# Handing over from the Mamba stage to the split FFN stage: where the product stores are waited for, and when the second tile's gates run

A Trainium2 kernel in raw Bass, reviewed for correctness before it was run.

## The reference

~~~python
import numpy as np
import jax
import jax.numpy as jnp
def _softmax(x, axis=-1):
    return jax.nn.softmax(x, axis=axis)
def _gelu(x):
    return jax.nn.gelu(x, approximate=True)
def _silu(x):
    return jax.nn.silu(x)
def _sigmoid(x):
    return jax.nn.sigmoid(x)
def _layernorm(x, axis=-1, eps=1e-05):
    m = jnp.mean(x, axis=axis, keepdims=True)
    v = jnp.var(x, axis=axis, keepdims=True)
    return (x - m) / jnp.sqrt(v + eps)
def _scatter_add(tgt, idx, src, axis=0):
    return tgt.at[idx].add(src)
def _segment_sum(src, seg, n):
    return jax.ops.segment_sum(src, seg, n)
kernel_name = 'mk_seq_postln_d1_jaxref_r4_5918de'
def setup_inputs(seed: int=0):
    np.random.seed(seed)
    _w = jnp.asarray
    def _L0_attn_setup():
        import jax, jax.numpy as jnp
        import numpy as np
        def _mamba_fwd(hidden_states, in_proj_w, conv_w, conv_b, x_proj_w, dt_proj_w, dt_proj_b, A_log, D_param, out_proj_w):
            Bsz, L, _ = hidden_states.shape
            d_inner = conv_w.shape[0]
            n = A_log.shape[1]
            r = dt_proj_w.shape[1]
            xz = jnp.einsum('bld,ed->ble', hidden_states, in_proj_w)
            x, z = (xz[..., :d_inner], xz[..., d_inner:])
            x_bdl = jnp.transpose(x, (0, 2, 1))
            kern = conv_w[:, None, :]
            xc = jax.lax.conv_general_dilated(x_bdl, kern, window_strides=(1,), padding=[(conv_w.shape[1] - 1, 0)], dimension_numbers=('NCH', 'OIH', 'NCH'), feature_group_count=d_inner)
            xc = xc + conv_b[None, :, None]
            xc = xc * jax.nn.sigmoid(xc)
            u = jnp.transpose(xc, (0, 2, 1))
            x_dbl = jnp.einsum('bld,ed->ble', u, x_proj_w)
            dt_lo = x_dbl[..., :r]
            B_ssm = x_dbl[..., r:r + n]
            C_ssm = x_dbl[..., r + n:]
            delta = jax.nn.softplus(jnp.einsum('blr,dr->bld', dt_lo, dt_proj_w) + dt_proj_b)
            A = -jnp.exp(A_log)
            def step(h, inp):
                d_t, u_t, b_t, c_t = inp
                dA = jnp.exp(d_t[..., None] * A)
                h = dA * h + (d_t * u_t)[..., None] * b_t[:, None, :]
                y_t = jnp.einsum('bdn,bn->bd', h, c_t)
                return (h, y_t)
            h0 = jnp.zeros((Bsz, d_inner, n), dtype=u.dtype)
            xs = (jnp.transpose(delta, (1, 0, 2)), jnp.transpose(u, (1, 0, 2)), jnp.transpose(B_ssm, (1, 0, 2)), jnp.transpose(C_ssm, (1, 0, 2)))
            _, ys = jax.lax.scan(step, h0, xs)
            y = jnp.transpose(ys, (1, 0, 2)) + u * D_param
            y = y * (z * jax.nn.sigmoid(z))
            return jnp.einsum('bld,ed->ble', y, out_proj_w)
        key = jax.random.key(seed)
        ks = jax.random.split(key, 10)
        B, L, D_MODEL = (2, 512, 256)
        D_INNER, N, W, R = (512, 16, 4, 64)
        s = 0.02
        return {'hidden_states': jax.random.normal(ks[0], (B, L, D_MODEL), jnp.float32), 'in_proj_w': jax.random.normal(ks[1], (2 * D_INNER, D_MODEL), jnp.float32) * s, 'conv_w': jax.random.normal(ks[2], (D_INNER, W), jnp.float32) * 0.2, 'conv_b': jax.random.normal(ks[3], (D_INNER,), jnp.float32) * 0.02, 'x_proj_w': jax.random.normal(ks[4], (R + 2 * N, D_INNER), jnp.float32) * s, 'dt_proj_w': jax.random.normal(ks[5], (D_INNER, R), jnp.float32) * R ** (-0.5), 'dt_proj_b': jnp.log(jnp.expm1(jnp.exp(jax.random.uniform(ks[6], (D_INNER,), jnp.float32, np.log(0.001), np.log(0.1)))) + 1e-20), 'A_log': jnp.log(jnp.broadcast_to(jnp.arange(1, N + 1, dtype=jnp.float32), (D_INNER, N))), 'D_param': jnp.ones((D_INNER,), jnp.float32), 'out_proj_w': jax.random.normal(ks[7], (D_MODEL, D_INNER), jnp.float32) * s}
    _L0_attn_in = _L0_attn_setup()
    def _L0_ffn_setup():
        import jax, jax.numpy as jnp
        import numpy as np
        D_IN, D_HID = (256, 1024)
        def _ternary(key, shape):
            return jax.random.randint(key, shape, -1, 2).astype(jnp.float32)
        def _tlin(x, w, s):
            return jnp.einsum('bsi,oi->bso', x, w) * s
        key = jax.random.key(seed)
        ks = jax.random.split(key, 12)
        inv = lambda fan: 1.0 / np.sqrt(fan).astype(np.float32)
        return {'x': jax.random.normal(ks[0], (4, 512, D_IN), dtype=jnp.float32), 'w1_w': _ternary(ks[1], (D_HID, D_IN)), 'w1_s': jax.random.uniform(ks[2], (D_HID,), dtype=jnp.float32) * inv(D_IN), 'w2_w': _ternary(ks[3], (D_HID, D_IN)), 'w2_s': jax.random.uniform(ks[4], (D_HID,), dtype=jnp.float32) * inv(D_IN), 'h1_w': _ternary(ks[5], (D_HID, D_HID)), 'h1_s': jax.random.uniform(ks[6], (D_HID,), dtype=jnp.float32) * inv(D_HID), 'h2_w': _ternary(ks[7], (D_HID, D_HID)), 'h2_s': jax.random.uniform(ks[8], (D_HID,), dtype=jnp.float32) * inv(D_HID), 'w3_w': _ternary(ks[9], (D_IN, D_HID)), 'w3_s': jax.random.uniform(ks[10], (D_IN,), dtype=jnp.float32) * inv(D_HID)}
    _L0_ffn_in = _L0_ffn_setup()
    _d = {'L0_attn_hidden_states': _L0_attn_in['hidden_states'], 'L0_attn_in_proj_w': _L0_attn_in['in_proj_w'], 'L0_attn_conv_w': _L0_attn_in['conv_w'], 'L0_attn_conv_b': _L0_attn_in['conv_b'], 'L0_attn_x_proj_w': _L0_attn_in['x_proj_w'], 'L0_attn_dt_proj_w': _L0_attn_in['dt_proj_w'], 'L0_attn_dt_proj_b': _L0_attn_in['dt_proj_b'], 'L0_attn_A_log': _L0_attn_in['A_log'], 'L0_attn_D_param': _L0_attn_in['D_param'], 'L0_attn_out_proj_w': _L0_attn_in['out_proj_w'], 'L0_ffn_w1_w': _L0_ffn_in['w1_w'], 'L0_ffn_w1_s': _L0_ffn_in['w1_s'], 'L0_ffn_w2_w': _L0_ffn_in['w2_w'], 'L0_ffn_w2_s': _L0_ffn_in['w2_s'], 'L0_ffn_h1_w': _L0_ffn_in['h1_w'], 'L0_ffn_h1_s': _L0_ffn_in['h1_s'], 'L0_ffn_h2_w': _L0_ffn_in['h2_w'], 'L0_ffn_h2_s': _L0_ffn_in['h2_s'], 'L0_ffn_w3_w': _L0_ffn_in['w3_w'], 'L0_ffn_w3_s': _L0_ffn_in['w3_s']}
    _x0 = _d['L0_attn_hidden_states']
    _d['L0_attn_hidden_states'] = jax.random.normal(jax.random.fold_in(jax.random.key(seed), 1), (4, 2048, 256), dtype=_x0.dtype)
    del _x0
    return _d
def reference(L0_attn_hidden_states, L0_attn_in_proj_w, L0_attn_conv_w, L0_attn_conv_b, L0_attn_x_proj_w, L0_attn_dt_proj_w, L0_attn_dt_proj_b, L0_attn_A_log, L0_attn_D_param, L0_attn_out_proj_w, L0_ffn_w1_w, L0_ffn_w1_s, L0_ffn_w2_w, L0_ffn_w2_s, L0_ffn_h1_w, L0_ffn_h1_s, L0_ffn_h2_w, L0_ffn_h2_s, L0_ffn_w3_w, L0_ffn_w3_s):
    def _L0_attn_ref(hidden_states, in_proj_w, conv_w, conv_b, x_proj_w, dt_proj_w, dt_proj_b, A_log, D_param, out_proj_w):
        import jax, jax.numpy as jnp
        import numpy as np
        def _mamba_fwd(hidden_states, in_proj_w, conv_w, conv_b, x_proj_w, dt_proj_w, dt_proj_b, A_log, D_param, out_proj_w):
            Bsz, L, _ = hidden_states.shape
            d_inner = conv_w.shape[0]
            n = A_log.shape[1]
            r = dt_proj_w.shape[1]
            xz = jnp.einsum('bld,ed->ble', hidden_states, in_proj_w)
            x, z = (xz[..., :d_inner], xz[..., d_inner:])
            x_bdl = jnp.transpose(x, (0, 2, 1))
            kern = conv_w[:, None, :]
            xc = jax.lax.conv_general_dilated(x_bdl, kern, window_strides=(1,), padding=[(conv_w.shape[1] - 1, 0)], dimension_numbers=('NCH', 'OIH', 'NCH'), feature_group_count=d_inner)
            xc = xc + conv_b[None, :, None]
            xc = xc * jax.nn.sigmoid(xc)
            u = jnp.transpose(xc, (0, 2, 1))
            x_dbl = jnp.einsum('bld,ed->ble', u, x_proj_w)
            dt_lo = x_dbl[..., :r]
            B_ssm = x_dbl[..., r:r + n]
            C_ssm = x_dbl[..., r + n:]
            delta = jax.nn.softplus(jnp.einsum('blr,dr->bld', dt_lo, dt_proj_w) + dt_proj_b)
            A = -jnp.exp(A_log)
            def step(h, inp):
                d_t, u_t, b_t, c_t = inp
                dA = jnp.exp(d_t[..., None] * A)
                h = dA * h + (d_t * u_t)[..., None] * b_t[:, None, :]
                y_t = jnp.einsum('bdn,bn->bd', h, c_t)
                return (h, y_t)
            h0 = jnp.zeros((Bsz, d_inner, n), dtype=u.dtype)
            xs = (jnp.transpose(delta, (1, 0, 2)), jnp.transpose(u, (1, 0, 2)), jnp.transpose(B_ssm, (1, 0, 2)), jnp.transpose(C_ssm, (1, 0, 2)))
            _, ys = jax.lax.scan(step, h0, xs)
            y = jnp.transpose(ys, (1, 0, 2)) + u * D_param
            y = y * (z * jax.nn.sigmoid(z))
            return jnp.einsum('bld,ed->ble', y, out_proj_w)
        return _mamba_fwd(hidden_states, in_proj_w, conv_w, conv_b, x_proj_w, dt_proj_w, dt_proj_b, A_log, D_param, out_proj_w)
    def _L0_ffn_ref(x, w1_w, w1_s, w2_w, w2_s, h1_w, h1_s, h2_w, h2_s, w3_w, w3_s):
        import jax, jax.numpy as jnp
        import numpy as np
        D_IN, D_HID = (256, 1024)
        def _ternary(key, shape):
            return jax.random.randint(key, shape, -1, 2).astype(jnp.float32)
        def _tlin(x, w, s):
            return jnp.einsum('bsi,oi->bso', x, w) * s
        h = jax.nn.silu(_tlin(x, w1_w, w1_s)) * _tlin(x, w2_w, w2_s)
        h = jax.nn.gelu(_tlin(h, h1_w, h1_s), approximate=False)
        h = jax.nn.gelu(_tlin(h, h2_w, h2_s), approximate=False)
        return _tlin(h, w3_w, w3_s)
    x = L0_attn_hidden_states
    x = _layernorm(x + _L0_attn_ref(x, L0_attn_in_proj_w, L0_attn_conv_w, L0_attn_conv_b, L0_attn_x_proj_w, L0_attn_dt_proj_w, L0_attn_dt_proj_b, L0_attn_A_log, L0_attn_D_param, L0_attn_out_proj_w), axis=-1)
    x = _layernorm(x + _L0_ffn_ref(x, L0_ffn_w1_w, L0_ffn_w1_s, L0_ffn_w2_w, L0_ffn_w2_s, L0_ffn_h1_w, L0_ffn_h1_s, L0_ffn_h2_w, L0_ffn_h2_s, L0_ffn_w3_w, L0_ffn_w3_s), axis=-1)
    return x
_drawn_inputs = setup_inputs
def setup_inputs(seed=0):
    import zlib
    import numpy as np
    out = dict(_drawn_inputs(seed))
    spreads = {'L0_attn_D_param': (1.0, 0.6)}
    factors = {'L0_attn_in_proj_w': 8.0,
     'L0_attn_conv_w': 8.0,
     'L0_attn_conv_b': 8.0,
     'L0_attn_x_proj_w': 8.0,
     'L0_attn_dt_proj_w': 8.0,
     'L0_attn_dt_proj_b': 8.0,
     'L0_attn_A_log': 8.0,
     'L0_attn_out_proj_w': 8.0,
     'L0_ffn_w1_w': 8.0,
     'L0_ffn_w1_s': 8.0,
     'L0_ffn_w2_w': 8.0,
     'L0_ffn_w2_s': 8.0,
     'L0_ffn_h1_w': 8.0,
     'L0_ffn_h1_s': 8.0,
     'L0_ffn_h2_w': 8.0,
     'L0_ffn_h2_s': 8.0,
     'L0_ffn_w3_w': 8.0,
     'L0_ffn_w3_s': 8.0}
    for name, (base, spread) in spreads.items():
        noise = np.random.default_rng([zlib.crc32(name.encode()), seed]).standard_normal(out[name].shape)
        drawn = base * np.exp(spread * noise) if base else spread * noise
        out[name] = jnp.asarray(drawn.astype(out[name].dtype))
    for name, factor in factors.items():
        out[name] = (out[name] * factor).astype(out[name].dtype)
    return out
~~~

## The kernel before

This version passed the check below.

Parts that the change does not touch are left out, as marked.

~~~python
import concourse.bass as bass
from concourse import mybir
from contextlib import ExitStack
from dataclasses import dataclass
import math
import numpy as np
F32 = mybir.dt.float32
F32R = mybir.dt.float32r
BF16 = mybir.dt.bfloat16
I32 = mybir.dt.int32
ALU = mybir.AluOpType
ACT = mybir.ActivationFunctionType
P = 128
BATCH, SEQ, DM = 4, 2048, 256
DI, NS, DTR, TAPS = 512, 16, 64, 4
DH = 1024
NT = 512
TILES_B = SEQ // NT
TILES = BATCH * TILES_B
KM, KI, KH = DM // P, DI // P, DH // P
SUB = NT // P
GD, GN = 32, 4
QN = NS // GN
JC = P // GD
NK = KI * QN
NG = NK * JC
GC = QN * JC
HSTEPS, DBSTEPS, HCSTEPS = 3, 2, 2
HG = 2
TURNS = JC // HG
QV = QN - 1
EPS = 1e-5
EXP_LN = "natural_log_exp_and_others"
RSQRT_SEED = float(0x5F3759DF)
# ... lines 35 to 43 left out
class SeqTile(Tile):
    OF_STEP = TILES_B
    def number(self):
        return self.b * TILES_B + self.tt if isinstance(self.b, int) else None
class PairTile(Tile):
    OF_STEP = 2
# ... lines 50 to 53 left out
BEFORE = SeqTile(0, -1)
OPENING = SeqTile(0, 0)
SECOND = SeqTile(0, 1)
LAST_ROW = [SeqTile(BATCH - 1, tt) for tt in range(TILES_B)]
PAST = SeqTile(BATCH, 0)
def tile_before(t):
    return SeqTile(t.b, t.tt - 1)
OFF = 20
CONV_SLOTS = [2 * i // 3 for i in range(KI * TAPS)]
CONV_ORDER = (1, 2, 3, 0)
SILU_U_SLOT = 12
XD_SLOTS = range(14, 14 + KI)
DT_SLOTS = (20, 38, 54, 6)
Z_SLOTS = range(26, 26 + KI * KM)
ROWS_SLOTS = (42, 44, 46, 50, 54)
ROWS = len(ROWS_SLOTS)
X_SLOTS = (47, 48, 49, 49, 51, 52, 53, 53)
ROWS_OF = (QN, QV, QN + 1, QN + 2, QN + 3)
ROWS_BANK, X_BANK = (1, 0, 1, 0, 1), (0, 1, 1, 0)
FOLD_AFTER = 10
SKIP_AFTER, GATE_AFTER = GC - JC + FOLD_AFTER + 1, GC - JC + FOLD_AFTER + 3
SILU_Z_SLOT = 63
OUT_SLOTS = {55: ((0, 0, 2),), 56: ((1, 0, 2),), 57: ((0, 3, 3), (1, 3, 3)), 59: ((2, 0, 3),), 60: ((3, 0, 3),)}
SUM_SLOTS = (58, 59, 61, 62)
LN_SLOT = 15
EXP_LEAD = 2
XT_PLACES = ((16, 2), (18, 1))
AB_PLACES = ((23, 0), (25, 0), (28, 2), (30, 2), (32, 2), (34, 2), (36, 2), (38, 1), (40, 1), (41, 0), (44, 2), (46, 2),
             (48, 2), (50, 2), (52, 2), (60, 2))
AB = len(AB_PLACES)
ABRING = 3
W12_SLOTS = (2, 30)
W12_FIRST = 40
PIECE = DH
H1_PIECES, H2_PIECES, W3_PIECES = KH, KH, KH * DM // PIECE
PIECES = H1_PIECES + H2_PIECES + W3_PIECES
CHECKS_FIRST, CHECK_SLOT, CHECK_W2_SLOT = 14, 28, 32
ROUND_SLOTS = (8, 12, 16, 20, 24, 28, 32, 36)
RAW_PLACES = 3
GATE_SLOT, FIRST_SLOT = 42, 51
FIRST_BANKS = (5, 6, 7, 3)
EARLY_POOL_PIECES = 4
PAST_BANKS = (0, 4, 2, 1)
DECAY_BANK = [g % 3 if g < NG - 1 else 1 for g in range(NG)]
H_SLOT = [k % HSTEPS if k < NK - 1 else 1 for k in range(NK)]
# ... lines 99 to 102 left out
def at_group(t, n):
    return (t, n) if n < NG else (t.following(), n - NG)
def dt_places(t, i, offset):
    for c in range(KI):
        if i == (DT_SLOTS[c] + offset) % NG:
            wraps = DT_SLOTS[c] + offset >= NG
            yield (t if c == KI - 1 or wraps else t.following()), c
class Places:
    def __init__(self, nc, first):
        self.nc, self.next, self.first_byte = nc, first, {}
    def __call__(self, name, shape, dt=F32, at=None):
        if at is None:
            at = self.next
            self.next = at + (4 * math.prod(shape[1:]) + 31) // 32 * 32
        self.first_byte[name] = at
        return self.nc.alloc_sbuf_tensor_at(name, shape, dt, offset=at)
@dataclass
class Kept:
    sc: object
    h1: object
    h2: list
    w3: object
    first_parts: list
    mid: list
    hring: list
    ends: int
    others: int
    s3b: int
    sc_at: int
    abr: list
def mamba_stage(nc, sems, flag, xT, x, in_wT, conv_w, conv_b, xp_wT, dt_wT, dt_b, A_log, D_param, out_wT,
                fold, spread, ident, w1T, w2T, h1T, h2T, w3T, scales, d_rows, du_rows, w12, x1, ab):
    ctx = ExitStack()
    with ctx:
        def sem(name):
            return sems.enter_context(nc.semaphore(name))
        sb = Places(nc, (nc.sbuf_base + 31) // 32 * 32)
        w_in = sb("w_in", [P, KM, 2 * DI])
        w_conv = sb("w_conv", [P, KI, TAPS, P])
        xb = sb("xb", [P, KI, TAPS - 1 + NT])
        uz0 = sb("uz0", [P, 2 * KI - 1, NT])
        xT_sb = sb("xT_sb", [P, KM, NT])
        a_end = sb.next
        d_bc0 = sb("d_bc0", [P, JC, NT])
        du_bc0 = sb("du_bc0", [P, JC, NT])
        d_bc1 = sb("d_bc1", [P, JC, NT])
# ... lines 149 to 165 left out
        u0 = sb("u0", [P, NT])
        w_out = sb("w_out", [P, KI, DM])
        x_t = [sb(f"x_t{i}", [P, KM, NT], F32R) for i in range(2)]
        w12_sb = [sb(f"w12_{i}", [P, 2, KM, P], F32R) for i in range(2)]
# ... lines 170 to 186 left out
        losses = sb("losses", [P, 2 * KM + PIECES])
        raw_at = sb.next
        last_raw = sb("raw2", [P, PIECE])
        h1_r = sb("h1_r", [P, KH * DH], F32R, at=sb.first_byte["w_in"])
        after_h1 = sb.first_byte["w_in"] + 4 * KH * DH
        raw_bytes = [after_h1, after_h1 + 4 * PIECE, raw_at]
        raw = [sb("raw0", [P, PIECE], at=raw_bytes[0]), sb("raw1", [P, PIECE], at=raw_bytes[1]), last_raw]
        ones = sb("ones", [P, P], at=after_h1 + 8 * PIECE)
        assert after_h1 + 8 * PIECE + 4 * DM <= a_end
        first_bytes = [sb.first_byte["sp_e"] + 8 * NT * m for m in range(2)]
        first_bytes += [sb.first_byte["d_bc0"] + 8 * NT * m for m in range(4)] + raw_bytes[0:2]
# ... lines 198 to 200 left out
                       sb("first_lo", [P, KH, NT], F32R, at=sb.first_byte["d_bc1"])]
        h2_r = [sb("h2_r0", [P, KH // 2 * DH], F32R, at=sb.first_byte["d_bc0"]),
                sb("h2_r1", [P, KH // 2 * DH], F32R, at=sb.first_byte["sp_e"])]
        after_h2 = sb.first_byte["sp_e"] + 2 * KH * DH
        w3_r = sb("w3_r", [P, KH * DM], F32R, at=after_h2)
        assert after_h2 + 4 * KH * DM + 8 * NT <= sb.first_byte["uz1"]
        mid = [sb(f"mid{j}", [P, KH, NT], F32R, at=sb.first_byte["h"] + 4 * KH * NT * j) for j in range(2)]
        hring = [sb(f"hring{i}", [P, NT], at=sb.first_byte["h"] + 8 * KH * NT + 4 * NT * i) for i in range(4)]
        past_w12 = w12_sb + [sb(f"past_w12_{m}", [P, 2, KM, P], F32R, at=raw_bytes[m // 2] + 8 * KM * P * (m % 2))
                             for m in range(KH - 2)]
        open_bytes = [sb.first_byte["d_bc0"] + 4 * PIECE * i for i in (0, 1, 2, 3, 4, 5, 6, 7, 8, 9, 10, 11, 16, 17, 18, 19, 20, 21)]
        open_raw = [sb(f"open_raw{i}", [P, PIECE], at=at) for i, at in enumerate(open_bytes)]
        open_r = [sb(f"open_r{i}", [P, PIECE], F32R, at=sb.first_byte["c_rows"] + 4 * PIECE * i) for i in range(2)]
        kept = Kept(sc, h1_r, h2_r, w3_r, first_parts, mid, hring, ends=sb.first_byte["uz1"],
                    others=sb.first_byte["uz1"] + 8 * KH * NT, s3b=after_h1 + 8 * PIECE, sc_at=sb.first_byte["sc"],
                    abr=[after_h1, after_h1 + 8 * NT, after_h2 + 4 * KH * DM, raw_at])
        bank = [ctx.enter_context(nc.psum_tensor(f"bank{i}", [P, NT], F32)) for i in range(8)]
        p_mm, p_dt, p_b, p_y, decays = bank[0:2], bank[2], bank[3], bank[4], bank[5:8]
        weights_in = sem("weights_in")
        zeroed = sem("zeroed")
        a_exp = sem("a_exp")
        consts = sem("consts")
        xT_in, x_in, x1_out = sem("xT_in"), sem("x_in"), sem("x1_out")
        x_mm, z_mm, conv_mm, xd_mm, rows_mm, dt_mm, out_mm = (
            sem(s) for s in ("x_mm", "z_mm", "conv_mm", "xd_mm", "rows_mm", "dt_mm", "out_mm"))
        x_sb, z_sb, conv_sb, xd_sb, xd_lo, rows_sb, dt_sb, out_sb = (
            sem(s) for s in ("x_sb", "z_sb", "conv_sb", "xd_sb", "xd_lo", "rows_sb", "dt_sb", "out_sb"))
        halo, silu_u, silu_z = sem("halo"), sem("silu_u"), sem("silu_z")
        sp_act = sem("sp_act")
        sp_dve = sem("sp_dve")
        delta, du = sem("delta"), sem("du")
# ... lines 232 to 240 left out
        folded = sem("folded")
        y_sb, gated = sem("y_sb"), sem("gated")
        ln_dve, ln_act, ln_pool, ln_out = sem("ln_dve"), sem("ln_act"), sem("ln_pool"), sem("ln_out")
        w12_raw, w12_round, w12_out = sem("w12_raw"), sem("w12_round"), sem("w12_out")
        tr_mm, xt_hi, xt_mm, xt_lo = sem("tr_mm"), sem("xt_hi"), sem("xt_mm"), sem("xt_lo")
        ab_mm, ab_sb = sem("ab_mm"), sem("ab_sb")
        w12_in = [sem(f"w12_in{i}") for i in range(2)]
        ab_out = [sem(f"ab_out{i}") for i in range(ABRING)]
        waited = sem("waited")
        sc_in, past_w12_in = sem("sc_in"), sem("past_w12_in")
# ... lines 251 to 258 left out
        def raw_piece(j):
            if j < H1_PIECES + H2_PIECES:
                return (h1T, h2T)[j // H1_PIECES][j % H1_PIECES * P:(j % H1_PIECES + 1) * P, :]
            at = (j - H1_PIECES - H2_PIECES) * PIECE // DM * P
            return w3T[at:at + PIECE // DM * P, :].rearrange("(k p) c -> p k c", p=P)
        def load_piece(sp, dst, j):
            if j >= H1_PIECES + H2_PIECES:
                dst = dst.rearrange("p (k c) -> p k c", c=DM)
            return sp.dma_start(dst, raw_piece(j))
        def pool_piece(j):
            if j < H2_PIECES:
                half = KH // 2
                return h2_r[j // half][:, j % half * PIECE:(j % half + 1) * PIECE]
            return w3_r[:, (j - H2_PIECES) * PIECE:(j - H2_PIECES + 1) * PIECE]
        def u_of(t, c):
            return uz[t.tt % 2][:, c - 1, :] if c else u0[:]
        def z_of(t, c):
            return uz[t.tt % 2][:, KI - 1 + c, :]
        def xt_done(t, n):
            return t.count(KM, n + XT0)
        def ab_uses(e):
            return 16 * len(range(e % ABRING, AB, ABRING))
        def ab_done(t, n):
            return t.count(AB, n + AB0)
        N_NEWTON = 7
        DECAY0, SCANNED0, SAVED0, HC0, FOLDED0, DVE0, POOL0, OUT0, GATED0 = 2 * GC, 2 * JC, NK, TURNS * QN, HCSTEPS, 2 * QV, 2, SUB + 1, KI
        XT0, AB0, ABOUT0 = KM, AB, 16
        COPIES = 16 * GN
        def product_bank(t, e):
            return bank[AB_PLACES[e][1] if exists(t) else PAST_BANKS[e % len(PAST_BANKS)]]
        def product_before(t, e):
            for before in range(e - 1, -1, -1):
                if product_bank(t, before) is product_bank(t, e):
                    return before
        block = ctx.enter_context(nc.Block())
        WEIGHTS = 12
        def w12_piece(i):
            at = KM * (i % 2)
            return h[:, i // 2, at:at + KM, :].rearrange("p a t -> p (a t)")
        @block.sync
        def _(sp):
            for dst, src in (
                (w_in[:], in_wT.rearrange("(k p) e -> p k e", p=P)),
                (w_xp[:], xp_wT.rearrange("(k p) e -> p k e", p=P)),
                (w_dt[:], dt_wT),
                (w_out[:], out_wT.rearrange("(k p) e -> p k e", p=P)),
                (taps[:], conv_w.rearrange("(k p) w -> p k w", p=P)),
                (cb[:], conv_b),
                (dtb[:], dt_b),
                (dpar[:], D_param),
# ... lines 309 to 416 left out
            closing(LAST_ROW[-1])
            sp.wait_ge(x1_out, PAST.count(16, 16))
        @block.tensor
        def _(pe):
# ... lines 421 to 488 left out
            def rows(t, r):
# ... lines 490 to 494 left out
                else:
                    pe.wait_ge(rows_sb, t.count(ROWS, 2 if r == 2 else r))
                    if r > 2 and exists(nxt):
                        pe.wait_ge(x_sb, nxt.count(KI, 1 if r == 3 else 3))
                spread_rows(p_mm[ROWS_BANK[r]], t, ROWS_OF[r], rows_mm)
            def spread_rows(dst, t, which, done):
                pe.matmul(dst[:], spread_w[:, which, :], bc[t.tt % 2][DTR:P, :], start=True, stop=True).then_inc(done, 1)
            def early(t, i):
                for use, slot in enumerate(X_SLOTS):
# ... lines 504 to 520 left out
            def project(t, s, k_first, k_last):
                pe.wait_ge(gated, t.count(KI, k_last + 1 + GATED0))
                if k_first == 0:
                    nxt = t.following()
# ... lines 525 to 542 left out
            def transposed(t, k, step):
                dst = bank[XT_PLACES[k][1]]
                if step == 0:
                    if k == 0:
                        pe.wait_ge(ln_out, t.count(SUB, SUB))
                        pe.wait_ge(sp_dve, t.count(2 * KI, 2 * KI) if exists(t) else t.count(2 * KI, 0))
                    elif exists(t.following()):
                        pe.wait_ge(conv_sb, t.following().count(KI, KI))
# ... lines 551 to 555 left out
            def ffn_product(t, e):
# ... lines 557 to 570 left out
                if exists(nxt):
# ... lines 572 to 574 left out
                    elif e in (7, 9):
                        pe.wait_ge(z_sb, nxt.count(KI, 3 if e == 7 else 4))
                    elif e in (2, 10, 15):
                        pe.wait_ge(sp_dve, nxt.count(2 * KI, 2 + 2 * (2, 10, 15).index(e)))
# ... lines 579 to 655 left out
        def _(act):
# ... lines 657 to 666 left out
            def front(t, i):
                par = t.tt % 2
                for j in range(KI):
# ... lines 670 to 672 left out
                    if i == CONV_SLOTS[TAPS * j + TAPS - 1] + 1:
                        act.wait_ge(conv_mm, t.count(KI, j + 1))
                        c = CONV_ORDER[j]
                        if c == 0:
                            act.wait_ge(gated, t.count(KI, 1 - KI + GATED0))
                        act.activation(u_of(t, c), p_mm[j % 2][:], ACT.Identity,
                                       bias=cb[:, c:c + 1]).then_inc(conv_sb, 1)
# ... lines 680 to 784 left out
            def store(t, e):
                at = (ab[0:TILES].rearrange("(b q) e p t -> b q e p t", q=TILES_B)[t.b, t.tt, e] if exists(t)
                      else ab[TILES, e])
                act.wait_ge(ab_sb, ab_done(t, e + 1))
                act.dma_start(at, ab_sbuf[e % ABRING][:]).then_inc(ab_out[e % ABRING], 16)
            def transposed(t, k, step):
                src = bank[XT_PLACES[k][1]]
# ... lines 792 to 797 left out
            def copy_product(t, e):
                act.wait_ge(ab_mm, t.count(AB, e + 1))
                act.wait_ge(ab_out[e % ABRING], t.count(ab_uses(e), 16 * (e // ABRING) + ABOUT0))
                act.activation(ab_sbuf[e % ABRING][:], product_bank(t, e)[:], ACT.Copy, scale=-1.0).then_inc(ab_sb, 1)
            def ffn(t, i):
                for k in range(KM):
# ... lines 804 to 874 left out
            def tile(t):
                nxt = t.following()
                for i in range(NG):
# ... lines 878 to 901 left out
                    if exists(nxt.following()):
                        early(nxt.following(), i)
                    if exists(t):
                        ffn(t, i)
                    if t is LAST_ROW[-1]:
                        closing_pass(t, i)
                if exists(t):
                    ffn_stores(t, NG)
            tile(BEFORE)
            with act.Fori(0, BATCH - 1) as b:
                for tt in range(TILES_B):
                    tile(SeqTile(b, tt))
            for t in LAST_ROW:
                tile(t)
            closing()
            for k in range(ABRING):
                act.wait_ge(ab_out[k], PAST.count(ab_uses(k), ab_uses(k) + ABOUT0))
        @block.gpsimd
        def _(pool):
            pool.memset(zeros[:], 0.0).then_inc(zeroed, 1)
            pool.sem_inc(hc_done, HC0)
            pool.sem_inc(db_pool, POOL0)
            pool.sem_inc(gated, GATED0)
            def times_c(t, k):
                q = k % QN
                if k < QN:
                    pool.wait_ge(rows_sb, t.count(ROWS, q + 2 if q else 1))
                pool.wait_ge(folded, t.count(NK, k - HCSTEPS + 1 + FOLDED0))
                for at in range(0, JC, HG):
                    pool.wait_ge(scanned, t.count(NG, JC * k + at + HG + SCANNED0))
                    pool.tensor_tensor(hc[:, k % HCSTEPS, at:at + HG], h[:, H_SLOT[k], at:at + HG],
                                       c_rows[:, q, :].unsqueeze(1).broadcast_to([P, HG, NT]), ALU.mult
# ... lines 934 to 952 left out
            def gate(t, c):
                pool.wait_ge(y_sb, t.count(KI, c + 1 + 1))
                pool.wait_ge(silu_z, t.count(1, 1))
                pool.tensor_tensor(z_of(t, c), u_of(t, c), z_of(t, c), ALU.mult).then_inc(gated, 1)
            def norm(t):
                def done(n):
                    pool.wait_ge(ln_pool, t.count(N_NEWTON, n))
                    pool.sem_inc(waited, 1)
# ... lines 961 to 1026 left out
        def _(dve):
# ... lines 1028 to 1085 left out
            def residual(t, s):
                dve.wait_ge(out_mm, t.count(SUB, s + 1))
                if s == 0:
                    dve.wait_ge(x_in, t.count(16, 16))
                dve.tensor_tensor(res[:, s, :], p_mm[s % 2][:, 0:DM], res[:, s, :], ALU.add).then_inc(out_sb, 1)
            STATS_SLOT, AGGR_SLOT = 1, 5
            def norm(t, i):
# ... lines 1093 to 1187 left out
N_RSTD = 3 + 4 * 4
# ... lines 1189 to 1202 left out
W_COLS = (2 * KM + 2 * KH) * DH + KH * DM
W1_AT, W2_AT, H1_AT, H2_AT, W3_AT = 0, KM * DH, 2 * KM * DH, (2 * KM + KH) * DH, (2 * KM + 2 * KH) * DH
def split_stage(nc, sems, ctx, branch, kept, x1, ab, s3, out):
    parts = 2
    sb = Places(nc, kept.others)
    def sem(name):
        return sems.enter_context(nc.semaphore("s_" + name))
    RING, HBANKS = 4, 4
    x_nat = [sb(f"s_x_nat{i}", [P, SUB, DM]) for i in range(2)]
    res = sb("s_res", [P, SUB, DM])
    s3b = sb("s_s3b", [P, DM], at=kept.s3b)
    stats = sb("s_stats", [P, SUB, 6])
    mv = sb("s_mv", [P, SUB, 2])
    var4, y4, a4 = (sb(f"s_{name}", [P, SUB]) for name in ("var4", "y4", "a4"))
    assert sb.next <= min(at for at in kept.abr if at > kept.ends) and sb.next <= kept.sc_at
    ends = [kept.first_parts,
            [sb(f"s_end{j}", [P, KH, NT], F32R, at=kept.ends + 4 * KH * NT * j) for j in range(parts)]]
    mid, hring = kept.mid, kept.hring
    abr = [sb(f"s_abr{i}", [P, 2, NT], at=at) for i, at in enumerate(kept.abr)]
    sc = kept.sc
    bank = [ctx.enter_context(nc.psum_tensor(f"s_bank{i}", [P, NT], F32)) for i in range(HBANKS + 2)]
    p_h, p_o = bank[0:HBANKS], bank[HBANKS:]
    consts_in, stored = sem("consts_in"), sem("stored")
    x_in = [sem("x_in0"), sem("x_in1")]
    ab_in = [sem(f"ab_in{i}") for i in range(RING)]
    h_mm, o_mm = sem("h_mm"), sem("o_mm")
    silu, gate, gate_hi, gate_lo = sem("silu"), sem("gate"), sem("gate_hi"), sem("gate_lo")
    gelu, hi, lo = sem("gelu"), sem("hi"), sem("lo")
    scaled, summed = sem("scaled"), sem("summed")
    ln_dve, ln_out = sem("ln_dve"), sem("ln_out")
    waited = sem("waited")
    STEPS = TILES // PairTile.OF_STEP
    first = PairTile(0, 0)
    second = first.following()
    last_pair = [PairTile(STEPS - 1, tt) for tt in range(2)]
    GELU0, LO0, OUT0, SCALED0, SUMMED0 = HBANKS, RING, SUB, SUB, SUB
    L2 = 2 * KH
    def hidden_weights(layer, k, m):
        if layer == 0:
            return kept.h1[:, k * DH + m * P:k * DH + (m + 1) * P]
        half = KH // 2
        return kept.h2[k // half][:, k % half * DH + m * P:k % half * DH + (m + 1) * P]
    def exists(t):
        return not isinstance(t.b, int) or t.b < STEPS
    block = ctx.enter_context(nc.Block())
    @block.sync
    def _(sp):
        def body():
            sp.dma_start(s3b[:], s3).then_inc(consts_in, 16)
            for i in range(RING):
                sp.sem_inc(ab_in[i], 16 * KH // RING)
            def load(t):
                row = t.b * (2 * NT) + t.tt * NT
                sp.dma_start(x_nat[t.tt][:], x1[bass.ds(row, NT), :].rearrange("(s p) c -> p s c", p=P))\
                  .then_inc(x_in[t.tt], 16)
            def load_products(t, m):
                src = ab[1:TILES + 1].rearrange("(b q) e p t -> b q e p t", q=2)[t.b, t.tt, 2 * m:2 * m + 2]
                sp.dma_start(abr[m % RING][:], src.rearrange("e p t -> p e t")).then_inc(ab_in[m % RING], 16)
            def load_half(t, half):
                for m in range(half * RING, (half + 1) * RING):
                    sp.wait_ge(gate_lo, t.count(KH, m - RING + 1))
                    sp.sem_inc(waited, 1)
                    load_products(t, m)
            def tile(t):
                nxt = t.following()
                if exists(nxt):
                    sp.wait_ge(summed, t.count(SUB, SUMMED0))
                    sp.sem_inc(waited, 1)
                    load(nxt)
                    load_half(nxt, 1)
                    if exists(nxt.following()):
                        load_half(nxt.following(), 0)
                sp.wait_ge(ln_out, t.count(SUB, SUB))
                sp.sem_inc(waited, 1)
                sp.dma_start(out[bass.ds(t.b * (2 * NT) + t.tt * NT, NT), :]
                             .rearrange("(s p) c -> p s c", p=P), res[:]).then_inc(stored, 16)
            load(first)
            load_half(second, 0)
            tile(first)
            tile(second)
            with sp.Fori(1, STEPS - 1) as b:
                for tt in range(2):
                    tile(PairTile(b, tt))
            for t in last_pair:
                tile(t)
            sp.wait_ge(stored, 16 * TILES + 16)
        branch(sp, body)
    @block.tensor
    def _(pe):
        def body():
            pe.sem_inc(o_mm, OUT0)
            def hidden(t, layer):
                ins = (ends[t.tt], mid)[layer]
                for m in range(KH):
                    pe.wait_ge(gelu, t.count(L2, layer * KH + m - HBANKS + 1 + GELU0))
                    for k in range(KH):
                        if m == 0 and layer == 0:
                            pe.wait_ge(gate_lo, t.count(KH, k + 1))
                        elif m == 0:
                            pe.wait_ge(lo, t.count(L2, k + 1 + LO0))
                        for j in range(parts):
                            last = pe.matmul(p_h[m % HBANKS][:], hidden_weights(layer, k, m), ins[j][:, k, :],
                                             start=k == 0 and j == 0, stop=k == KH - 1 and j == parts - 1)
                    last.then_inc(h_mm, 1)
            def output(t):
# ... lines 1308 to 1332 left out
    def _(act):
        def body():
# ... lines 1335 to 1338 left out
            def gate_high(t, m):
                act.wait_ge(gate, t.count(KH, m + 1))
                act.activation(ends[t.tt][0][:, m, :], abr[m % RING][:, 1, :], ACT.Copy).then_inc(gate_hi, 1)
            def gate_silu(t, m):
                act.wait_ge(ab_in[m % RING], t.count(16 * KH // RING, 16 * (m // RING + 1)))
                a = abr[m % RING][:, 0, :]
                act.activation(a, a, ACT.Silu, scale=sc[:, 0, m:m + 1]).then_inc(silu, 1)
            def gated(t, half, step):
                if step == 0:
                    for m in range(RING):
                        gate_silu(t, half * RING + m)
                elif step <= RING:
                    gate_high(t, half * RING + step - 1)
            def hidden(t, layer):
                dst = (mid, ends[t.tt])[layer][0]
                for m in range(KH):
                    c = layer * KH + m
                    act.wait_ge(h_mm, t.count(L2, c + 1))
                    act.wait_ge(lo, t.count(L2, c - RING + 1 + LO0))
                    act.activation(hring[c % RING][:], p_h[m % HBANKS][:], ACT.Gelu,
                                   scale=sc[:, 2 + layer, m:m + 1]).then_inc(gelu, 1)
                    act.wait_ge(gelu, t.count(L2, c + 1 + GELU0))
                    act.activation(dst[:, m, :], hring[c % RING][:], ACT.Copy).then_inc(hi, 1)
                    if m and t is not first and exists(t.following()):
                        if layer == 0 and m == 1:
                            act.wait_ge(o_mm, t.count(SUB, OUT0))
                        gated(t.following(), layer, m - 1)
            for half in range(2):
                for step in range(RING + 1):
                    gated(second, half, step)
            hidden(first, 1)
            hidden(second, 0)
            hidden(second, 1)
            with act.Fori(1, STEPS - 1) as b:
                for tt in range(2):
                    hidden(PairTile(b, tt), 0)
                    hidden(PairTile(b, tt), 1)
            for t in last_pair:
                hidden(t, 0)
                hidden(t, 1)
        branch(act, body)
    @block.vector
    def _(dve):
        def body():
            dve.sem_inc(lo, KH + LO0)
# ... lines 1384 to 1388 left out
            def gate_low(t, m):
                dve.wait_ge(gate_hi, t.count(KH, m + 1))
                dve.tensor_tensor(ends[t.tt][1][:, m, :], abr[m % RING][:, 1, :],
                                  ends[t.tt][0][:, m, :].bitcast(F32), ALU.subtract).then_inc(gate_lo, 1)
            def gate_product(t, m):
                dve.wait_ge(silu, t.count(KH, m + 1))
                a, b = abr[m % RING][:, 0, :], abr[m % RING][:, 1, :]
                dve.scalar_tensor_tensor(out=b, in0=b, scalar=sc[:, 1, m:m + 1], in1=a,
                                         op0=ALU.mult, op1=ALU.mult).then_inc(gate, 1)
            def gated(t, half, step):
                if step == 0:
                    gate_product(t, half * RING)
                if step < RING - 1:
                    gate_product(t, half * RING + step + 1)
                if 1 <= step <= RING:
                    gate_low(t, half * RING + step - 1)
            def hidden(t, layer):
                dst = (mid, ends[t.tt])[layer]
                for m in range(KH):
                    c = layer * KH + m
                    dve.wait_ge(hi, t.count(L2, c + 1))
                    dve.tensor_tensor(dst[1][:, m, :], hring[c % RING][:], dst[0][:, m, :].bitcast(F32),
                                      ALU.subtract).then_inc(lo, 1)
                    if m and t is not first and exists(t.following()):
                        gated(t.following(), layer, m - 1)
            def residual(t):
                for s in range(SUB):
                    dve.wait_ge(o_mm, t.count(SUB, s + 1 + OUT0))
                    if s == 0:
                        dve.wait_ge(consts_in, 16)
                        dve.wait_ge(stored, t.count(16, 16))
                        dve.wait_ge(x_in[t.tt], t.b * 16 + 16)
                    dve.tensor_tensor(res[:, s, :], p_o[s % 2][:, 0:DM], s3b[:], ALU.mult).then_inc(scaled, 1)
                    dve.wait_ge(scaled, t.count(SUB, s + 1 + SCALED0))
                    dve.tensor_tensor(res[:, s, :], res[:, s, :], x_nat[t.tt][:, s, :], ALU.add).then_inc(summed, 1)
            N_LN = 2 * SUB + 1 + 3 + 16
            def norm(t):
                count = [2 * SUB]
                def link(ins):
                    count[0] += 1
# ... lines 1429 to 1434 left out
                dve.sem_inc(waited, 1)
                for s in range(SUB):
                    dve.bn_aggr(mv[:, s, :], stats[:, s, :]).then_inc(ln_dve, 1)
                dve.wait_ge(ln_dve, t.count(N_LN, 2 * SUB))
                link(dve.tensor_copy(var4[:], mv[:, :, 1:2].rearrange("p a b -> p (a b)")))
                for n in range(N_RSTD):
                    link(rstd_step(dve, n, var4, y4, a4))
                for s in range(SUB):
                    dve.tensor_scalar(res[:, s, :], res[:, s, :], mv[:, s, 0:1], y4[:, s:s + 1],
                                      ALU.subtract, ALU.mult).then_inc(ln_out, 1)
            def tile(t):
                hidden(t, 0)
                hidden(t, 1)
                residual(t)
                norm(t)
            for half in range(2):
                for step in range(RING + 1):
                    gated(second, half, step)
            hidden(first, 1)
            residual(first)
            norm(first)
            tile(second)
            with dve.Fori(1, STEPS - 1) as b:
                for tt in range(2):
                    tile(PairTile(b, tt))
            for t in last_pair:
                tile(t)
        branch(dve, body)
def float32_stage(nc, sems, ctx, branch, weights, x1, scales, s3, ident, out):
    def sb(name, shape, dt=F32):
        return ctx.enter_context(nc.sbuf_tensor("g_" + name, shape, dt))
    def sem(name):
        return sems.enter_context(nc.semaphore("g_" + name))
    x_nat = [sb(f"x_nat{i}", [P, SUB, DM]) for i in range(2)]
    x_t = [sb(f"x_t{i}", [P, KM, NT]) for i in range(2)]
    acts = [sb(f"act{i}", [P, KH, NT]) for i in range(2)]
    silu_t = [sb(f"silu{i}", [P, NT]) for i in range(2)]
    res = sb("res", [P, SUB, DM])
    sc = sb("sc", [P, 4, KH])
    s3b = sb("s3b", [P, DM])
    idn = sb("idn", [P, P])
    stats = sb("stats", [P, SUB, 6])
    mv = sb("mv", [P, SUB, 2])
    var4, y4, a4 = sb("var4", [P, SUB]), sb("y4", [P, SUB]), sb("a4", [P, SUB])
    bank = [ctx.enter_context(nc.psum_tensor(f"g_bank{i}", [P, NT], F32)) for i in range(8)]
# ... lines 1480 to 1488 left out
    STEPS = TILES // PairTile.OF_STEP
# ... lines 1490 to 1523 left out
    def _(pe):
        def body():
# ... lines 1526 to 1533 left out
            def transposes(t):
                pe.wait_ge(x_in[t.tt], t.b * 16 + 16)
                for k in range(KM):
# ... lines 1537 to 1541 left out
                    last.then_inc(tr_mm, 1)
            def gated(t):
                pe.wait_ge(xt_sb, t.count(KM, KM))
                for m in range(KH):
# ... lines 1546 to 1548 left out
                    product(p_w2[m % 2][:], KM, W2_AT, x_t[t.tt], DH, m * P).then_inc(w2_mm, 1)
            def hidden(t, layer):
                w_at = (H1_AT, H2_AT)[layer]
                def arrived(k):
# ... lines 1553 to 1556 left out
                for m in range(KH):
                    pe.wait_ge(gelu, t.count(2 * KH, layer * KH + m + 1))
                    product(p_h[m % 2][:], KH, w_at, acts[layer], DH, m * P,
                            arrived if m == 0 else None).then_inc(h_mm, 1)
                    if layer == 1 and m == 3 and exists(t.following()):
                        transposes(t.following())
# ... lines 1563 to 1591 left out
    def _(act):
        def body():
# ... lines 1594 to 1596 left out
            def transposed(t):
                for k in range(KM):
                    act.wait_ge(tr_mm, t.count(KM, k + 1))
                    act.activation(x_t[t.tt][:, k, :], p_o[k][:], ACT.Copy).then_inc(xt_sb, 1)
            def gated(t):
                for m in range(KH):
                    act.wait_ge(w1_mm, t.count(KH, m + 1))
                    if m > 1 or t is not first:
                        act.wait_ge(gate, t.count(KH, m - 2 + 1 + 2))
                    act.activation(silu_t[m % 2][:], p_w1[m % 2][:], ACT.Silu,
                                   scale=sc[:, 0, m:m + 1]).then_inc(silu, 1)
            def hidden(t, layer):
                for m in range(KH):
                    act.wait_ge(h_mm, t.count(2 * KH, layer * KH + m + 1))
                    act.activation(acts[1 - layer][:, m, :], p_h[m % 2][:], ACT.Gelu,
                                   scale=sc[:, 2 + layer, m:m + 1]).then_inc(gelu, 1)
                    if layer == 1 and m == 4 and exists(t.following()):
                        transposed(t.following())
# ... lines 1615 to 1628 left out
    def _(dve):
        def body():
# ... lines 1631 to 1634 left out
            dve.sem_inc(stored, 16)
            def gated(t):
                for m in range(KH):
                    dve.wait_ge(w2_mm, t.count(KH, m + 1))
# ... lines 1639 to 1641 left out
            def residual(t):
                for s in range(SUB):
                    dve.wait_ge(o_mm, t.count(SUB, s + 1))
                    if s == 0:
                        dve.wait_ge(stored, t.count(16, 16))
                    dve.tensor_tensor(res[:, s, :], p_o[s % 2][:, 0:DM], s3b[:], ALU.mult).then_inc(scaled, 1)
                    dve.wait_ge(scaled, t.count(SUB, s + 1 + 4))
                    dve.tensor_tensor(res[:, s, :], res[:, s, :], x_nat[t.tt][:, s, :], ALU.add).then_inc(summed, 1)
            N_LN = 2 * SUB + 1 + 3 + 16
# ... lines 1651 to 1687 left out
def load_float32_weights(nc, sems, ctx, a, branch):
    weights = ctx.enter_context(nc.sbuf_tensor("weights_f32", [P, W_COLS], F32))
    loaded = sems.enter_context(nc.semaphore("weights_f32_in"))
# ... lines 1691 to 1702 left out
def program(nc, a, rows, w12, x1, ab, out):
    with ExitStack() as sems:
        flag = sems.enter_context(nc.sbuf_tensor("flag", [P, 1], I32))
# ... lines 1706 to 1731 left out
def kernel(**inputs):
# ... lines 1733 to 1753 left out
    aps = {k: nc.dram_tensor(f"in_{k}", x.shape, mybir.dt.from_np(x.dtype), kind="ExternalInput").ap()
           for k, x in arrays.items()}
    x1 = nc.dram_tensor("x1", (TILES + 1, SUB, P, DM), F32, kind="Internal").ap()
    w12 = nc.dram_tensor("w12", (KH, P, 2, KM, P), F32, kind="Internal").ap()
    ab = nc.dram_tensor("ab", (TILES + 1, 2 * KH, P, NT), F32, kind="Internal").ap()
    out = nc.dram_tensor("out", (BATCH, SEQ, DM), F32, kind="ExternalOutput").ap()
    rows = [[nc.dram_tensor(f"{s}_rows{i}", (P, NT), F32, kind="Internal").ap() for i in range(2)] for s in ("d", "du")]
# ... lines 1761 to 1764 left out
~~~

## The change

The change shortens the seam between the two stages. The Activation engine no longer waits at the end of the Mamba stage for its last product stores. The semaphores and final counts travel in `kept.stores`, and the sync queue of the split stage waits for them after its first loads. The second tile's gates, formerly run before `hidden(first, 1)`, are spread over that layer's chunks by `gate_steps`, so that on Activation and Vector the layer no longer waits for all of them, and the gate work and its loads run alongside.

~~~diff
--- before.py
+++ after.py
@@ -129,8 +129,9 @@
     others: int
     s3b: int
     sc_at: int
     abr: list
+    stores: list
 def mamba_stage(nc, sems, flag, xT, x, in_wT, conv_w, conv_b, xp_wT, dt_wT, dt_b, A_log, D_param, out_wT,
                 fold, spread, ident, w1T, w2T, h1T, h2T, w3T, scales, d_rows, du_rows, w12, x1, ab):
     ctx = ExitStack()
     with ctx:
@@ -212,9 +213,9 @@
         open_raw = [sb(f"open_raw{i}", [P, PIECE], at=at) for i, at in enumerate(open_bytes)]
         open_r = [sb(f"open_r{i}", [P, PIECE], F32R, at=sb.first_byte["c_rows"] + 4 * PIECE * i) for i in range(2)]
         kept = Kept(sc, h1_r, h2_r, w3_r, first_parts, mid, hring, ends=sb.first_byte["uz1"],
                     others=sb.first_byte["uz1"] + 8 * KH * NT, s3b=after_h1 + 8 * PIECE, sc_at=sb.first_byte["sc"],
-                    abr=[after_h1, after_h1 + 8 * NT, after_h2 + 4 * KH * DM, raw_at])
+                    abr=[after_h1, after_h1 + 8 * NT, after_h2 + 4 * KH * DM, raw_at], stores=[])
         bank = [ctx.enter_context(nc.psum_tensor(f"bank{i}", [P, NT], F32)) for i in range(8)]
         p_mm, p_dt, p_b, p_y, decays = bank[0:2], bank[2], bank[3], bank[4], bank[5:8]
         weights_in = sem("weights_in")
         zeroed = sem("zeroed")
@@ -289,8 +290,9 @@
         def product_before(t, e):
             for before in range(e - 1, -1, -1):
                 if product_bank(t, before) is product_bank(t, e):
                     return before
+        kept.stores += [(ab_out[k], PAST.count(ab_uses(k), ab_uses(k) + ABOUT0)) for k in range(ABRING)]
         block = ctx.enter_context(nc.Block())
         WEIGHTS = 12
         def w12_piece(i):
             at = KM * (i % 2)
@@ -913,10 +915,8 @@
                     tile(SeqTile(b, tt))
             for t in LAST_ROW:
                 tile(t)
             closing()
-            for k in range(ABRING):
-                act.wait_ge(ab_out[k], PAST.count(ab_uses(k), ab_uses(k) + ABOUT0))
         @block.gpsimd
         def _(pool):
             pool.memset(zeros[:], 0.0).then_inc(zeroed, 1)
             pool.sem_inc(hc_done, HC0)
@@ -1236,8 +1236,12 @@
     second = first.following()
     last_pair = [PairTile(STEPS - 1, tt) for tt in range(2)]
     GELU0, LO0, OUT0, SCALED0, SUMMED0 = HBANKS, RING, SUB, SUB, SUB
     L2 = 2 * KH
+    def gate_steps(t, layer, m):
+        if t is not first:
+            return [(layer, m - 1)] if m else []
+        return [[], [(0, 0)], [(0, 1), (0, 2)], [(0, 3), (0, 4)], [(1, 0)], [(1, 1), (1, 2)], [(1, 3), (1, 4)], []][m]
     def hidden_weights(layer, k, m):
         if layer == 0:
             return kept.h1[:, k * DH + m * P:k * DH + (m + 1) * P]
         half = KH // 2
@@ -1275,10 +1279,12 @@
                 sp.wait_ge(ln_out, t.count(SUB, SUB))
                 sp.sem_inc(waited, 1)
                 sp.dma_start(out[bass.ds(t.b * (2 * NT) + t.tt * NT, NT), :]
                              .rearrange("(s p) c -> p s c", p=P), res[:]).then_inc(stored, 16)
+            load_half(second, 0)
             load(first)
-            load_half(second, 0)
+            for stored_ab, done in kept.stores:
+                sp.wait_ge(stored_ab, done)
             tile(first)
             tile(second)
             with sp.Fori(1, STEPS - 1) as b:
                 for tt in range(2):
@@ -1358,15 +1364,13 @@
                     act.activation(hring[c % RING][:], p_h[m % HBANKS][:], ACT.Gelu,
                                    scale=sc[:, 2 + layer, m:m + 1]).then_inc(gelu, 1)
                     act.wait_ge(gelu, t.count(L2, c + 1 + GELU0))
                     act.activation(dst[:, m, :], hring[c % RING][:], ACT.Copy).then_inc(hi, 1)
-                    if m and t is not first and exists(t.following()):
+                    if exists(t.following()):
                         if layer == 0 and m == 1:
                             act.wait_ge(o_mm, t.count(SUB, OUT0))
-                        gated(t.following(), layer, m - 1)
-            for half in range(2):
-                for step in range(RING + 1):
-                    gated(second, half, step)
+                        for half, step in gate_steps(t, layer, m):
+                            gated(t.following(), half, step)
             hidden(first, 1)
             hidden(second, 0)
             hidden(second, 1)
             with act.Fori(1, STEPS - 1) as b:
@@ -1408,10 +1412,11 @@
                     c = layer * KH + m
                     dve.wait_ge(hi, t.count(L2, c + 1))
                     dve.tensor_tensor(dst[1][:, m, :], hring[c % RING][:], dst[0][:, m, :].bitcast(F32),
                                       ALU.subtract).then_inc(lo, 1)
-                    if m and t is not first and exists(t.following()):
-                        gated(t.following(), layer, m - 1)
+                    if exists(t.following()):
+                        for half, step in gate_steps(t, layer, m):
+                            gated(t.following(), half, step)
             def residual(t):
                 for s in range(SUB):
                     dve.wait_ge(o_mm, t.count(SUB, s + 1 + OUT0))
                     if s == 0:
@@ -1446,11 +1451,8 @@
                 hidden(t, 0)
                 hidden(t, 1)
                 residual(t)
                 norm(t)
-            for half in range(2):
-                for step in range(RING + 1):
-                    gated(second, half, step)
             hidden(first, 1)
             residual(first)
             norm(first)
             tile(second)
~~~

## The check

The check is the build for the chip, then a run in the instruction-level simulator with its race detector on. The run must end, and the outputs must be finite and agree with the reference within bounds. The ways it can end:

A. it passes
B. a data race: two accesses to the same memory (SBUF, PSUM or DRAM) that nothing orders, a PSUM bank conflict among them
C. a semaphore race: a wait that different increments can meet, or an increment or clear that is not ordered with a wait and can change what the wait sees
D. deadlock or hang: instructions wait on each other for ever, whether the build finds the cycle, the simulator stops, or the run times out
E. NaN or inf turns up in an output or on the way
F. wrong values: finite, but they differ from the reference by more than the check allows
G. a read of memory that was never written or still holds another tile's data, or an access out of bounds
H. the build refuses the kernel: no space, an operand or instruction that the hardware rules do not allow, or a check of the builder such as low-precision accumulation
I. the chip stops the program with an error

## The review, before the run

**Gate schedule: order and coverage.** For `first`, only `hidden(first, 1)` is called. `gate_steps` yields (0,0) at m=1, two steps each at m=2 and 3, (1,0) at m=4, and two steps each at m=5 and 6. All ten steps run once, in the old order, on both ACT and DVE. For other tiles the list is `[(layer, m - 1)] if m else []`, as before.

**Deadlock.**
- ACT m=1 needs `ab_in` at 32+16=48. The initial 32 plus one load from `load_half(second, 0)` gives 48.
- DVE m=1 makes products 0 and 1, so `gate_high` 0 and 1 at ACT m=2 can run.
- DVE m=2 makes products 2 and 3 and lows 0 and 1. ACT m=3 then finishes highs 2 and 3, and DVE m=3 finishes lows 2 and 3.
- At ACT m=4, `gate_silu` 4..7 needs `ab_in` 64. Those loads wait for `gate_lo` 9..12, which DVE reaches by m=3.
- SP's wait on `summed` for `first` asks only for the initial count. No cycle found.

**Ring and ends.** A slot of `abr` is reloaded only after `gate_low`, its last reader. `ends[1]` has no earlier user within this stage, so omitting the `o_mm` wait for `first` is safe. The hidden layer uses `mid`, `hring` and `ends[0]`.

**Counts.** `PAST.count(ab_uses(k), ab_uses(k) + ABOUT0)` is the old expression. `ab_out` lives in `sems`, so it outlives the Mamba stage. `ab_uses` and `ABOUT0` are defined before use.

**DRAM.** `load_half(second, 0)` reads `ab[2]`, chunks 0..7. ACT saw those stores complete through later `copy_product` waits, ahead of the stage boundary. `load(first)` reads `x1`, covered by `sp.wait_ge(x1_out, ...)`. The undrained stores write `ab[TILES]`, read only for the last tile and after the new wait.

**SBUF sources of the undrained stores.** This deserves the least trust. `copy_product` proves all but the last use of each ring slot. With AB=16 and ABRING=3, chunks 13, 14 and 15 may still be reading `ab_sbuf[1]`, `[2]` and `[0]` when the new stage begins. The Trainium skill, "DMA: Bandwidth & Descriptors", says only the full completion count shows a DMA has finished.

The split stage re-lays this memory. `kept.others` is `uz1 + 8 * KH * NT`, or 32768 bytes past `uz1`. If `uz1` directly precedes `u0`, the sizes are uz1 14336, u0 2048, w_out 4096, x_t 8192 and w12 4096. Their sum is exactly 32768. `s_x_nat0` would then start at the first buffer allocated after `w12_sb`.

`ab_sbuf` is not shown, but that is its natural place beside `x_t` and `w12_sb`. Its 2048-byte slots 0 and 1 would then lie under the 4096 bytes of `x_nat[0]`. SP issues `load(first)` before `for stored_ab, done in kept.stores`, so nothing would order that write after the stores' reads. The removed ACT wait did.

Later writes are covered. `x_nat[1]` is loaded in `tile(first)`, after the wait. `res` and the statistics are written by DVE after half-1 gates, which depend on loads issued behind the wait. Only `load(first)` and the half-0 traffic run ahead. If `ab_sbuf` starts at least 4096 bytes past `kept.others`, the placement is sound.

**Fallback branch.** `float32_stage` takes no `kept` and shows no wait on these stores. Ternary weights times 8 should be exact in the rounded format, so that branch should not run.

**Numerics and build.** The arithmetic and operand shapes are unchanged.

Chances: A 0.41, B 0.48, C 0.03, D 0.03, E 0.01, F 0.02, G 0.01, H 0.01, I 0.00.

Forecast: B

## The result

The version failed with a data race.

~~~text
RaceCondition: Single-core race (core 0)
WRITE(s_x_nat0_14702) without proper synchronization with prior op READ(ab0_80) that updates ab_out0 to 1648, but this WRITE only waited on ab_out0 >= 1632. Both are SDMA packets (numbered per (queue, engine) ring, over the whole run, in the order their producers registered them): prior is packets on HWDGE queue of Activation (qActDynamicHW) engines 0,1,2,3,4,5,6,7,8,9,10,11,12,13,14,15 (#410 on engine 0); current is packets on HWDGE queue of SP (qSPDynamicHW) engines 0,1,2,3,4,5,6,7,8,9,10,11,12,13,14,15 (#759 on engine 0): different DMA queues, and nothing but a waited semaphore orders packe [cut]
Prior Instruction I-9204 : ACT DMACopy wait:S[ab_sb]>=288 out=[dt.float32@ab_set+17760256:[[512, 128], [1, 512]]] in=[dt.float32@ab0_80_set:[[512, 128], [1, 512]]] queue=qActDynamicHW mode=Copy oob_is_err=True cce_op=AluOpType.bypass single_packet=False ant_dge_precooked=True  update:S[ab_out0]+=16
Current Instruction I-14748 :  SP DMACopy out=[dt.float32@s_x_nat0_14702_set:[[1024, 128], [256, 4], [1, 256]]] in=[dt.float32@x1_set+131072:[[256, 128], [32768, 4], [1, 256]]] queue=qSPDynamicHW mode=Copy oob_is_err=True cce_op=AluOpType.bypass single_packet=False ant_dge_precooked=True  update:S[s_x_in0]+=16
~~~

## The repair

A later version passed the same check. Against the failing version:

~~~diff
--- before.py
+++ after.py
@@ -1245,18 +1245,20 @@
         if layer == 0:
             return kept.h1[:, k * DH + m * P:k * DH + (m + 1) * P]
         half = KH // 2
         return kept.h2[k // half][:, k % half * DH + m * P:k % half * DH + (m + 1) * P]
     def exists(t):
         return not isinstance(t.b, int) or t.b < STEPS
     block = ctx.enter_context(nc.Block())
     @block.sync
     def _(sp):
+        for store_done, count in kept.stores:
+            sp.wait_ge(store_done, count)
         def body():
             sp.dma_start(s3b[:], s3).then_inc(consts_in, 16)
             for i in range(RING):
                 sp.sem_inc(ab_in[i], 16 * KH // RING)
             def load(t):
                 row = t.b * (2 * NT) + t.tt * NT
                 sp.dma_start(x_nat[t.tt][:], x1[bass.ds(row, NT), :].rearrange("(s p) c -> p s c", p=P))\
                   .then_inc(x_in[t.tt], 16)
             def load_products(t, m):
@@ -1274,22 +1276,20 @@
                     sp.sem_inc(waited, 1)
                     load(nxt)
                     load_half(nxt, 1)
                     if exists(nxt.following()):
                         load_half(nxt.following(), 0)
                 sp.wait_ge(ln_out, t.count(SUB, SUB))
                 sp.sem_inc(waited, 1)
                 sp.dma_start(out[bass.ds(t.b * (2 * NT) + t.tt * NT, NT), :]
                              .rearrange("(s p) c -> p s c", p=P), res[:]).then_inc(stored, 16)
+            load(first)
             load_half(second, 0)
-            load(first)
-            for stored_ab, done in kept.stores:
-                sp.wait_ge(stored_ab, done)
             tile(first)
             tile(second)
             with sp.Fori(1, STEPS - 1) as b:
                 for tt in range(2):
                     tile(PairTile(b, tt))
             for t in last_pair:
                 tile(t)
             sp.wait_ge(stored, 16 * TILES + 16)
         branch(sp, body)
~~~

## Which parts matter

Each of these was run through the same check:

- only the part of the repair at lines 1254 to 1254 (from `def body():`) of the failing version: passed the check
- only the part of the repair at lines 1283 to 1286 (from `load_half(second, 0)`) of the failing version: failed with a data race, as before

## Why

**The fault.** The change takes the last wait on the product stores out of Activation and gives it to SP. SP runs it one load too late:

- `load_half(second, 0)`
- `load(first)`
- `for stored_ab, done in kept.stores:` followed by `sp.wait_ge(stored_ab, done)`

`load(first)` writes `x_nat[0]`, which the split stage lays over Mamba-stage memory at `kept.others`. The tool message shows that this reaches bytes of `ab0`, the first slot of the `ab_sbuf` ring. A store out of that slot may still be reading it.

**The prior access.** It is an Activation DMA out of `ab0` that waits for `ab_sb` at 288. `store` waits for `ab_done(t, e + 1)`, which is `t.count(AB, e + 1 + AB0)`. With 16 tiles counted and `e` = 15, that is 256 + 16 + 16 = 288. The offset agrees: 17760256 is 16 · 1048576 + 15 · 65536, which is `ab[TILES, 15]`. So it is the last product store of the Mamba stage, and 15 mod 3 puts it in slot 0.

**The two counts.** Slot 0 has six uses a tile, so `ab_uses(0)` is 96. The final value is 16 · 96 + 96 + 16 = 1648, the value this store brings. The highest earlier wait is in `copy_product` for the same chunk: 1536 + 16 · 5 + 16 = 1632. That wait proves only that the previous use of the slot has ended. It is the "only waited on ab_out0 >= 1632" of the message. The body of `count` is left out, but all three numbers fit a tile index of 16.

**The current access.** It is an SP DMA into `s_x_nat0` from `x1` at 131072. One tile of `x1` holds 4 · 128 · 256 = 131072 elements. The source is therefore the block after the first, which fits the first tile's rows and `load(first)`. SP issues it before its own wait for 1648. The two DMAs are on different queues, and the wait behind the load cannot hold the load back.

In the version before, Activation waited for the same final counts at the end of its Mamba block, before the split stage began.

**The repair.** Its first part puts the loop over `kept.stores` at the head of the SP block, before `def body():`. SP then holds the full counts before it issues any load of this stage. Run alone, that part passed, so it is the whole cure. It is a real cure: the full count means the store has finished reading its slot. In that run the late waits stay in place and are merely redundant.

The second part swaps `load(first)` and `load_half(second, 0)` back and deletes the late waits. Alone it failed as before, and it leaves this stage with no wait on the stores at all. It is tidying. `gate_steps` and the spread gates on Activation and Vector are untouched by the repair and have no part in the race.

**Not settled.** The bytes where `ab_sbuf` starts are in lines left out. Whether slots 1 and 2, with chunks 13 and 14, also lie under a buffer written too early is not shown, since the tool reports one pair. A wait inside `body`, moved only above `load(first)`, should also order this pair (not run).

## On a chip

Yes, it could do harm: if the load of `x1` rows lands while the last store still reads `ab0`, chunk 15 of `ab[TILES]` receives wrong data, and the last tile's gate is computed from it with no error raised. This rests on the code and on the Trainium skill's "DMA: Bandwidth & Descriptors", which gives the waited completion semaphore as the ordering that a kernel author has between DMAs; whether the timing ever lets it happen is not shown.

## The review in hindsight

The review chose B and named the pair that the tool reported. The deciding step was "`copy_product` proves all but the last use of each ring slot", joined to "SP issues `load(first)` before `for stored_ab, done in kept.stores`". It also added up the buffer sizes from `uz1` to `w12_sb` and found exactly 32768, which pointed at the first bytes of `x_nat[0]`.

The placement of `ab_sbuf` had to stay conditional, because its allocation is left out, and the chances were close for that reason.

A small omission: "Only `load(first)` and the half-0 traffic run ahead" leaves out `sp.dma_start(s3b[:], s3)`, which is also issued before the wait, and the first writes of `hidden(first, 1)` to `hring` and `ends[0]`, which depend on nothing that SP issues behind the wait and have addresses of their own. The load of `s3b` goes to `kept.s3b`, in the area below `a_end`, and not to the region at `kept.others`, so the forecast is unaffected.

## What to carry to other kernels

When a wait is moved from the end of one stage into the next, list every access of the new stage, on any engine, that is not ordered after it, and compare their bytes with the buffers that the unfinished DMAs still read or write. A store holds its source buffer as well as its destination until it has finished, and to a DMA on another queue, as here, a wait for its full completion count shows that. In a ring of slots like this one, the reuse waits prove every use of a slot except the last, so the last one must be ordered in another way before the memory is laid out anew, here by the waits on `kept.stores`.
